# Edge-biased attention, relational graph convolution and gated residual with layer norms

A Trainium2 kernel in raw Bass, and a series of changes to it. Each change is traced through the code, then its result is given.

The weights pass through a four-slot ring as 144 units: `sync` loads `raw`, `scalar` copies the high part into `w_hi`, and `gpsimd` (`vector` for the first and the last unit) writes the remainder into `w_lo`. `tensor` forms each weight product as three matmuls over high and low parts, and `raw_loaded`, `hi_split`, `lo_split` and `unit_done` pace the ring. `vector` builds one-hot rows from the edge lists, `tensor` turns them into edge counts, and a flag, `stands`, selects a general counting path. Attention, a residual with a norm, the relation sums, a gate and a final norm follow, with tiles moving through eight PSUM banks. Every order between engines is a semaphore count.

## The inputs

The reference program's inputs, by name, type and shape:

~~~text
x: float32 [384, 1024]
src: int32 [6528]
dst: int32 [6528]
edge_type_5: int32 [6528]
edge_type_8: int32 [6528]
L0_gnn_edge_type_weights: float32 [4]
L0_gnn_wq: float32 [1024, 1024]
L0_gnn_bq: float32 [1024]
L0_gnn_wk: float32 [1024, 1024]
L0_gnn_bk: float32 [1024]
L0_gnn_wv: float32 [1024, 1024]
L0_gnn_bv: float32 [1024]
L0_gnn_wiq: float32 [1024, 1024]
L0_gnn_biq: float32 [1024]
L0_gnn_wik: float32 [1024, 1024]
L0_gnn_bik: float32 [1024]
L0_gnn_wiv: float32 [1024, 1024]
L0_gnn_biv: float32 [1024]
L0_gnn_wo: float32 [1024, 1024]
L0_gnn_bo: float32 [1024]
L1_gnn_weight: float32 [8, 1024, 1024]
L1_gnn_root: float32 [1024, 1024]
L1_gnn_bias: float32 [1024]
L1_gnn_w_gate: float32 [2048, 1024]
L1_gnn_b_gate: float32 [1024]
~~~

## The kernel

This version passes the check below. Parts that the changes do not touch are left out, as marked.

~~~python
import concourse.bass as bass
from concourse import mybir
from contextlib import ExitStack
F32 = mybir.dt.float32
F32R = mybir.dt.float32r
BF16 = mybir.dt.bfloat16
F16 = mybir.dt.float16
I32 = mybir.dt.int32
ALU = mybir.AluOpType
ACT = mybir.ActivationFunctionType
AX = mybir.AxisListType
P = 128
N = 384
NT = N // P
D = 1024
KT = D // P
H = 16
DH = D // H
E = 6528
EC = E // P
R = 8
EPS = 1e-5
HALF = 512
UNIT = KT * P
RING = 4
U_F1 = 0
U_F2 = 3 * KT
U_V2 = 5 * KT
U_WO = 6 * KT
U_ROOT = 7 * KT
U_REL = 8 * KT
U_GX = U_REL + R * KT
U_GU = U_GX + KT
UNITS = U_GU + KT
XC = 4
WARM_UP = 28
KEY_PIECES = 4
OH = 3
DIGIT_BITS = 3
DIGIT_SLOTS = 4
DIGIT_LIMIT = float(2 ** (DIGIT_BITS * R))
HALVES = ((0, 27), (27, EC))
FIELD = 4096
FIELD_BITS = 12
ABSENT = -1e30
SCORE_SCALE = 1.0 / (DH ** 0.5)
def build(nc, x_nat, x_t, edges, keys_src, keys_dst, type_w, bias_f, bo, bias, b_gate, weights, out):
    ctx = ExitStack()
    with ctx:
        base = nc.sbuf_base
        base = (base + 31) // 32 * 32
        place = [base]
        def region(size):
            at = place[0]
            place[0] += (size + 31) // 32 * 32
            return at
        def sb(name, cols, dt, at=None, parts=P):
            size = cols * (2 if dt in (BF16, F16) else 4)
            if at is None:
                at = region(size)
            return nc.alloc_sbuf_tensor_at(name, [parts, cols], dt, offset=at)
        raw = sb("raw", RING * UNIT, F32)
        w_hi = sb("w_hi", RING * UNIT, F32R)
        w_lo = sb("w_lo", RING * UNIT, F32R)
        ACTS = KT * N
        z1 = region(2 * 3 * ACTS * 4)
# ... lines 67 to 97 left out
        KEYS = E // KEY_PIECES
# ... lines 99 to 133 left out
        C_SRC, C_DST, C_CODE, C_REL = (i * EC for i in range(4))
# ... lines 135 to 154 left out
        bank = [ctx.enter_context(nc.psum_tensor(f"bank{i}", [P, HALF], F32)) for i in range(8)]
        def sem(name):
            return ctx.enter_context(nc.semaphore(name))
# ... lines 158 to 239 left out
        def used_after(n):
            half, p = divmod(n, 4)
            return 2 * EC + 4 * sum(b - a for a, b in HALVES[:half]) + (p + 1) * (HALVES[half][1] - HALVES[half][0])
        MASK_GROUPS = (0, 0, 0, 2, 2, 2, 2, 0)
        MASK_BEFORE_K2 = sum(MASK_GROUPS)
        assert (MASK_BEFORE_K2 + KT + 1) * OH == EC
        CNT_BANKS = 4
        def turned(t, half):
            return bank[(4 if t == 2 else 6) + half][:, :].rearrange("p (k n) -> p k n", k=KT // 2)
        def x1t_tile(x1t, t, half):
            return x1t[:, half * (ACTS // 2):(half + 1) * (ACTS // 2)]\
                .rearrange("p (k n) -> p k n", k=KT // 2)[:, :, t * P:(t + 1) * P]
        block = ctx.enter_context(nc.Block())
        @block.sync
        def _(sp):
            for c in range(XC):
                s = slice(c * ACTS // XC, (c + 1) * ACTS // XC)
                sp.dma_start(xt_raw[:, s], x_t[:, s]).then_inc(x_loaded[c], 16)
                if c == 0:
                    sp.dma_start(raw[:, 0:UNIT], weights[0]).then_inc(raw_loaded[0], 16)
            for j in range(1, RING):
                sp.dma_start(raw[:, j * UNIT:(j + 1) * UNIT], weights[j]).then_inc(raw_loaded[j], 16)
            sp.dma_start(bias_col[:, :], bias_f).then_inc(small_loaded, 16)
            sp.dma_start(erow_i[:, :], edges).then_inc(small_loaded, 16)
            sp.dma_start(tw[:, :], type_w.partition_broadcast(P)).then_inc(small_loaded, 16)
            def load(u, j):
                sp.wait_ge(lo_split, u - RING + 1)
                sp.dma_start(raw[:, j * UNIT:(j + 1) * UNIT],
                             weights[bass.ds(u, 1)].rearrange("a p n -> (a p) n")).then_inc(raw_loaded[j], 16)
            for u in range(RING, RING + 2 * KEY_PIECES):
                load(u, u % RING)
                c, half = divmod(u - RING, 2)
                piece = slice(c * E // KEY_PIECES, (c + 1) * E // KEY_PIECES)
                if half == 0:
                    sp.dma_start(key_src[:, piece], keys_src[piece].partition_broadcast(P)).then_inc(keys_loaded[c], 16)
                else:
                    sp.dma_start(key_dst[c][:, :], keys_dst[piece].partition_broadcast(P)).then_inc(keys_loaded[c], 16)
            with sp.Fori(2 + 2 * KEY_PIECES // RING - 1, U_WO // RING + 1) as i:
                for j in range(RING):
                    load(i * RING + j, j)
            sp.wait_ge(score_done, H * NT)
            sp.dma_start(x1[:, :], x_nat).then_inc(xres_loaded, 16)
            sp.wait_ge(logit_made, H * NT)
            sp.dma_start(row_bias[:, :], bo.partition_broadcast(P)).then_inc(bo_loaded, 16)
            with sp.Fori(U_WO // RING + 1, U_REL // RING) as i:
                for j in range(RING):
                    load(i * RING + j, j)
            sp.wait_ge(xb_made, 1)
            sp.dma_start(row_bias[:, :], bias.partition_broadcast(P)).then_inc(rb_loaded, 16)
            with sp.Fori(U_REL // RING, UNITS // RING) as i:
                for j in range(RING):
                    load(i * RING + j, j)
            sp.wait_ge(u_made, 2 * NT)
            sp.dma_start(row_bias[:, :], b_gate.partition_broadcast(P)).then_inc(bg_loaded, 16)
            for n in range(2 * NT):
                sp.wait_ge(out_made, n + 1)
                sp.dma_start(out[n // 2][:, n % 2 * HALF:(n % 2 + 1) * HALF],
                             result[:, n * HALF:(n + 1) * HALF]).then_inc(stored, 16)
            sp.wait_ge(stored, 16 * 2 * NT)
        @block.gpsimd
        def _(pool):
            g = nc.gpsimd
            g.memset(ident[:, :], 0.0).then_inc(const_made, 1)
            g.memset(ones[:, :], 1.0).then_inc(const_made, 1)
            g.memset(nhalf[:, :], -0.5).then_inc(const_made, 1)
            g.iota(iota_i[:, :], pattern=[[1, N]], base=0, channel_multiplier=0).then_inc(const_made, 1)
            g.iota(erow_s[:, 0:P], pattern=[[0, P]], base=CODE0, channel_multiplier=4).then_inc(const_made, 1)
            pool.wait_ge(const_made, 5)
            g.affine_select(out=ident[:, :], in_=ident[:, :], compare_op=ALU.not_equal, fill=1.0, base=0,
                            pattern=[[-1, P]], channel_multiplier=1).then_inc(const_made, 1)
            g.affine_select(out=later[:, :], in_=ones[:, :], compare_op=ALU.is_gt, fill=0.0, base=0,
                            pattern=[[1, P]], channel_multiplier=-1).then_inc(const_made, 1)
            def split_lo(u, j):
                pool.wait_ge(hi_split, u + 1)
                s = slice(j * UNIT, (j + 1) * UNIT)
                g.tensor_tensor(w_lo[:, s], raw[:, s], w_hi[:, s], ALU.subtract).then_inc(lo_split, 1)
            pool.wait_ge(lo_split, 1)
            for j in range(1, RING):
                split_lo(j, j)
            with pool.Fori(1, U_WO // RING + 1) as i:
                for j in range(RING):
                    split_lo(i * RING + j, j)
            for h in range(H):
                b = h % 3
                pool.wait_ge(rsum, h + 1)
                for t in range(NT):
                    s = slice(t * N, (t + 1) * N)
                    r = sm[:, 12 * b + 9 + t:12 * b + 10 + t]
                    g.tensor_scalar(prob[b][:, s], prob[b][:, s], r, 1.0, ALU.mult, ALU.mult).then_inc(prob_ready, 1)
            with pool.Fori(U_WO // RING + 1, U_ROOT // RING) as i:
                for j in range(RING):
                    split_lo(i * RING + j, j)
            for j in range(RING // 2):
                split_lo(U_ROOT + j, j)
            def inv_std(n):
                pool.wait_ge(var_made, n + 1)
                t = n % NT
                g.tensor_tensor(rstd[:, t:t + 1], vare[:, t:t + 1], nhalf[:, t:t + 1],
                                ALU.pow).then_inc(rstd_made, 1)
            for t in range(NT):
                inv_std(t)
            for j in range(RING // 2, RING):
                split_lo(U_ROOT + j, j)
            with pool.Fori(U_ROOT // RING + 1, UNITS // RING - 1) as i:
                for j in range(RING):
                    split_lo(i * RING + j, j)
            for j in range(RING - 1):
                split_lo(UNITS - RING + j, j)
            for t in range(NT):
                inv_std(NT + t)
        @block.scalar
        def _(act):
            a = nc.scalar
            def split_hi(u, j, i):
                act.wait_ge(raw_loaded[j], 16 * (i + 1))
                s = slice(j * UNIT, (j + 1) * UNIT)
                a.activation(w_hi[:, s], raw[:, s], ACT.Copy).then_inc(hi_split, 1)
            def split_unit(u):
                if u < UNITS:
                    if u >= RING:
                        act.wait_ge(unit_done, u - RING + 1)
                    split_hi(u, u % RING, u // RING)
            for c in range(XC):
                s = slice(c * ACTS // XC, (c + 1) * ACTS // XC)
                act.wait_ge(x_loaded[c], 16)
                a.activation(xt_hi[:, s], xt_raw[:, s], ACT.Copy).then_inc(x_hi, 1)
                if c == 0:
                    split_unit(0)
            for u in range(1, RING):
                split_unit(u)
            act.wait_ge(tw_dve, 1)
            a.activation(tw2[:, :], tw2[:, :], ACT.Exp).then_inc(tw_act, 1)
            act.wait_ge(tw_dve, 2)
            a.activation(tw2[:, :], tw2[:, :], ACT.Ln).then_inc(tw_act, 1)
            def split_next(first_round, j, lead=0):
                act.wait_ge(raw_loaded[j % RING], (first_round + (j - lead) // RING + 2) * 16)
                s = slice(j % RING * UNIT, (j % RING + 1) * UNIT)
                a.activation(w_hi[:, s], raw[:, s], ACT.Copy).then_inc(hi_split, 1)
            with act.Fori(0, 3) as i:
                for j in range(KT):
                    u = i * KT + j
# ... lines 381 to 401 left out
            def softmax(h):
                b = h % 3
                act.wait_ge(negmax, h + 1)
                if h >= 3:
                    act.wait_ge(p_turned, NT * (h - 2))
                for t in range(NT):
                    s = slice((h % 2 * NT + t) * N, (h % 2 * NT + t + 1) * N)
                    a.activation(prob[b][:, t * N:(t + 1) * N], logit[:, s], ACT.Exp, scale=SCORE_SCALE,
                                 bias=sm[:, 12 * b + 3 + t:12 * b + 4 + t],
                                 accum_out=sm[:, 12 * b + 6 + t:12 * b + 7 + t]).then_inc(exp_done, 1)
            def take_pt(h):
                b = h % 2
                for m in range(NT):
                    act.wait_ge(p_turned, NT * h + m + 1)
                    if h >= 2 and m == 0:
                        act.wait_ge(pv_done, h - 1)
                    s = slice((b * NT + m) * N, (b * NT + m + 1) * N)
                    a.activation(pt_hi[:, s], bank[4 + m][:, 0:N], ACT.Copy).then_inc(pt_hi_made, 1)
            def take_o(h):
                act.wait_ge(pv_done, h + 1)
                q = slice(DH * (h % 2), DH * (h % 2) + DH)
                s = slice(h // 2 * N, (h // 2 + 1) * N)
                a.activation(o_hi[q, s], bank[7][q, 0:N], ACT.Identity,
                             bias=bias_col[q, 5 * KT + h // 2:5 * KT + h // 2 + 1]).then_inc(o_hi_made, 1)
# ... lines 426 to 432 left out
            for r in range(R):
# ... lines 434 to 437 left out
                if r < RING:
                    split_unit(U_WO + RING + r)
            act.wait_ge(const_made, 7)
            a.activation(ones_r[:, :], ones[:, :], ACT.Copy).then_inc(ones_made, 1)
            for u in range(U_ROOT, U_ROOT + RING - 1):
                split_unit(u)
            def take_x1t(t):
                for half in range(2):
                    act.wait_ge(x1_turned, 2 * t + half + 1)
                    a.activation(x1t_tile(x1t_hi, t, half), turned(t, half), ACT.Copy).then_inc(x1t_hi_made, 1)
            take_x1t(0)
            act.wait_ge(counted_made, 1)
            stands = act.value_load(counted[0:1, 0:1], min_val=0, max_val=1)
            with act.If(stands == 0):
                for n in range(2 * 4):
                    act.wait_ge(oh_used, OH + used_after(n))
                    for t in range(NT):
                        m = n * NT + t
                        if m >= 2:
                            act.wait_ge(hist_decoded, m - 1)
                        a.activation(both_i[:, (m % 2) * N:(m % 2 + 1) * N], bank[(n % 2) * NT + t][:, 0:N],
                                     ACT.Copy).then_inc(hist_cast, 1)
                act.wait_ge(a_made, 1)
                a.activation(a_hi[:, :], a_cnt[:, :], ACT.Copy).then_inc(a_hi_made, 1)
            for r in range(R):
                act.wait_ge(cnt_summed, r + 1)
                a.activation(rcount[:, r * N:(r + 1) * N], bank[2 + r % CNT_BANKS][:, 0:N],
                             ACT.Copy).then_inc(cnt_taken, 1)
            for t in range(1, NT):
                take_x1t(t)
            for u in range(U_ROOT + RING - 1, U_REL + RING - 1):
                split_unit(u)
                if u == U_ROOT + RING - 1:
                    a.activation(x1h_hi[:, :], x1[:, :], ACT.Copy).then_inc(x1h_hi_made, 1)
            def take_mean(n, k):
                act.wait_ge(mean_scaled, n + 1)
                act.wait_ge(unit_done, n + (U_REL - 1))
                b = k % 2
                a.activation(mean_hi[:, b * N:(b + 1) * N], bank[6 + b][:, 0:N],
                             ACT.Copy).then_inc(mean_hi_made, 1)
            with act.Fori(0, R) as r:
                for k in range(KT):
                    n = r * KT + k
                    take_mean(n, k)
                    act.wait_ge(unit_done, n + U_REL)
                    split_next(r * 2 + U_REL // RING, k + RING - 1, RING)
            act.wait_ge(unit_done, U_GX)
            split_unit(U_GX + RING - 1)
            for k in range(KT):
                act.wait_ge(u_turned, k + 1)
                a.activation(ut_hi[:, k * N:(k + 1) * N], bank[6 + k % 2][:, 0:N],
                             ACT.Copy).then_inc(ut_hi_made, 1)
                if k % 2:
                    split_unit(U_GX + RING + k // 2)
            for t in range(NT):
                s = slice(t * D, (t + 1) * D)
                a.activation(gated[:, s], u_nat[:, s], ACT.Tanh).then_inc(tanh_made, 1)
                split_unit(U_GX + 2 * RING + t)
            for u in range(U_GX + 2 * RING + NT, UNITS):
                split_unit(u)
        @block.vector
        def _(v):
            d = nc.vector
            chained = [0]
            def after(ins):
                chained[0] += 1
                ins.then_inc(dve, 1)
                v.wait_ge(dve, chained[0])
            d.memset(src_oh[:, 0:N], 0.0).then_inc(warm_zeros, 1)
            d.memset(dup_junk[:, :], 0.0).then_inc(f_lo, RING)
            d.memset(sm[:, :], 0.0).then_inc(oh_used, OH)
            d.memset(rstd[:, :], 0.0).then_inc(mean_ready, 1)
            d.memset(dup[:, :], 0.0).then_inc(dup_found, 1)
            for c in range(XC):
                s = slice(c * ACTS // XC, (c + 1) * ACTS // XC)
                v.wait_ge(x_hi, c + 1)
                d.tensor_tensor(xt_lo[:, s], xt_raw[:, s], xt_hi[:, s], ALU.subtract).then_inc(x_ready, 1)
                if c == 0:
                    v.wait_ge(hi_split, 1)
                    d.tensor_tensor(w_lo[:, 0:UNIT], raw[:, 0:UNIT], w_hi[:, 0:UNIT],
                                    ALU.subtract).then_inc(lo_split, 1)
            v.wait_ge(small_loaded, 48)
            v.wait_ge(const_made, 5)
            d.tensor_copy(iota16[:, :], iota_i[:, :]).then_inc(rows_cast, 1)
            d.tensor_copy(erow_f[:, 0:2 * P], erow_i[:, 0:2 * P]).then_inc(rows_cast, 1)
            d.tensor_copy(erow_f[:, 3 * P:4 * P], erow_i[:, 3 * P:4 * P]).then_inc(rows_cast, 1)
            after(d.tensor_scalar(erow_s[:, P:2 * P], erow_i[:, 2 * P:3 * P], 3, None, ALU.add))
            after(d.tensor_scalar(erow_s[:, 2 * P:3 * P], erow_s[:, P:2 * P], 3, None, ALU.bitwise_and))
            after(d.tensor_tensor(erow_s[:, P:2 * P], erow_s[:, 2 * P:3 * P], erow_s[:, 0:P], ALU.add))
            d.tensor_scalar(erow_f[:, 2 * P:3 * P].bitcast(I32), erow_s[:, P:2 * P], 23, None,
                            ALU.logical_shift_left).then_inc(rows_cast, 1)
            after(d.tensor_scalar(tw3[:, :], tw[:, :], -1.0, None, ALU.mult))
            d.tensor_tensor(tw2[:, :], tw[:, :], tw3[:, :], ALU.min).then_inc(tw_dve, 1)
# ... lines 531 to 536 left out
            after(d.tensor_scalar(tw[:, :], tw3[:, :], 1.0 / SCORE_SCALE, None, ALU.mult))
            v.wait_ge(cols_turned, 4)
            after(d.tensor_copy(cols[:, :], bank[7][:, 0:4 * EC]))
            after(d.scalar_tensor_tensor(key_col[:, :], cols[:, C_SRC:C_SRC + EC], float(N),
# ... lines 541 to 544 left out
            def take_tile(u, j):
                v.wait_ge(f_hi, u + 1)
                d.scalar_tensor_tensor(t1_lo[:, bass.ds(u * N, N)], bank[j % RING][:, 0:N],
                                       bias_col[:, bass.ds(u, 1)], t1_hi[:, bass.ds(u * N, N)],
                                       ALU.add, ALU.subtract).then_inc(f_lo, 1)
            def make_keys(c):
                v.wait_ge(keys_loaded[c], 2 * 16)
                s = slice(c * E // KEY_PIECES, (c + 1) * E // KEY_PIECES)
                after(d.scalar_tensor_tensor(key_row[:, s], key_src[:, s], float(N), key_dst[c][:, :],
                                             ALU.mult, ALU.add))
# ... lines 555 to 557 left out
            def find_later(c):
                v.wait_ge(dup_found, c + 1)
                d.scalar_tensor_tensor(dup_junk[:, :], key_row[:, bass.ds(c * P, P)],
                                       key_col[:, bass.ds(c, 1)], later[:, :],
                                       ALU.is_equal, ALU.mult, accum_out=dup[:, bass.ds(c, 1)])\
                 .then_inc(dup_found, 1)
            def one_hots(c, n, slot, w, w_at):
                v.wait_ge(oh_used, n + 1)
                s = slice(slot * N, (slot + 1) * N)
                d.tensor_scalar(src_oh[:, s], iota16[:, :], cols[:, bass.ds(c + C_SRC, 1)], None,
                                ALU.is_equal).then_inc(oh_ready, 1)
                d.tensor_scalar(dst_oh[:, s], iota16[:, :], cols[:, bass.ds(c + C_DST, 1)],
                                w[:, bass.ds(c + w_at, 1)], ALU.is_equal, ALU.mult).then_inc(oh_ready, 1)
            def tile_and_chunks(u, c0, j):
                for c in range(OH):
                    one_hots(c0 + c, c0 + c, c, power8, 0)
                take_tile(u, j)
                for c in range(OH):
                    find_later(c0 + c)
# ... lines 577 to 589 left out
            def take_tile2(u, j):
                v.wait_ge(f_hi, u + (U_F2 + 1))
                d.scalar_tensor_tensor(t2_lo[:, bass.ds(u * N, N)], bank[j % RING][:, 0:N],
                                       bias_col[:, bass.ds(u + U_F2, 1)],
                                       t2_hi[:, bass.ds(u * N, N)],
                                       ALU.add, ALU.subtract).then_inc(f_lo, 1)
            for j in range(KT):
                if j == 2:
# ... lines 598 to 634 left out
            def take_v_lo(n):
                s = slice(n * HALF, (n + 1) * HALF)
                v.wait_ge(v_hi, n + 1)
                d.tensor_tensor(v2_lo[:, s], bank[n][:, :], v2_hi[:, s],
                                ALU.subtract).then_inc(v_ready, 1)
            def logits(h):
                b = h % 3
# ... lines 642 to 653 left out
            def sums(h):
                b = h % 3
                v.wait_ge(exp_done, NT * (h + 1))
                d.reciprocal(sm[:, 12 * b + 9:12 * b + 12], sm[:, 12 * b + 6:12 * b + 9]).then_inc(rsum, 1)
            def take_pt_lo(h):
                b = h % 2
                for m in range(NT):
                    v.wait_ge(pt_hi_made, NT * h + m + 1)
                    s = slice((b * NT + m) * N, (b * NT + m + 1) * N)
                    d.tensor_tensor(pt_lo[:, s], bank[4 + m][:, 0:N], pt_hi[:, s],
                                    ALU.subtract).then_inc(pt_ready, 1)
            def take_o_lo(h):
                v.wait_ge(o_hi_made, h + 1)
                q = slice(DH * (h % 2), DH * (h % 2) + DH)
                s = slice(h // 2 * N, (h // 2 + 1) * N)
                d.scalar_tensor_tensor(o_lo[q, s], bank[7][q, 0:N], bias_col[q, 5 * KT + h // 2:5 * KT + h // 2 + 1],
                                       o_hi[q, s], ALU.add, ALU.subtract).then_inc(o_ready, 1)
            for n in range(4):
                take_v_lo(n)
# ... lines 673 to 699 left out
            def row_stats(t, half, src):
                after(d.bn_stats(stats[:, 12 * t + 6 * half:12 * t + 6 * half + 6],
                                 src[:, t * D + half * HALF:t * D + (half + 1) * HALF]))
            def norm_stats(t):
                after(d.bn_aggr(mv[:, 2 * t:2 * t + 2], stats[:, 12 * t:12 * t + 12]))
                d.tensor_scalar(vare[:, t:t + 1], mv[:, 2 * t + 1:2 * t + 2], EPS, None,
                                ALU.add).then_inc(var_made, 1)
            def apply_norm(t):
                v.wait_ge(rstd_made, t + 1)
                s = slice(t * D, (t + 1) * D)
                d.tensor_scalar(x1[:, s], x1[:, s], mv[:, 2 * t:2 * t + 1], rstd[:, t:t + 1],
                                ALU.subtract, ALU.mult).then_inc(x1_made, 1)
            def take_x1t_lo(t):
                for half in range(2):
                    v.wait_ge(x1t_hi_made, 2 * t + half + 1)
                    d.tensor_tensor(x1t_tile(x1t_lo, t, half), turned(t, half), x1t_tile(x1t_hi, t, half),
                                    ALU.subtract).then_inc(x1t_ready, 1)
            for t in range(NT):
                if t < NT - 1:
                    v.wait_ge(wo_summed, t + 1)
                else:
                    v.wait_ge(unit_done, U_ROOT)
                for half in range(2):
                    s = slice(t * D + half * HALF, t * D + (half + 1) * HALF)
                    d.tensor_tensor(x1[:, s], bank[2 * t + half][:, :], x1[:, s], ALU.add).then_inc(res_made, 1)
                v.wait_ge(res_made, 2 * (t + 1))
                for half in range(2):
# ... lines 727 to 737 left out
            def general_counts():
                waited = [0]
                def then(ins):
                    waited[0] += 1
                    ins.then_inc(general, 1)
                    v.wait_ge(general, waited[0])
# ... lines 744 to 766 left out
                for n in range(8):
                    half, p = divmod(n, 4)
                    c0, c1 = HALVES[half]
                    with v.Fori(0, (c1 - c0) // OH) as i:
                        for j in range(OH):
                            one_hots(i * OH + (c0 + j), i * OH + (used + j), j, w_rel, p * EC)
                    used += c1 - c0
                    if n >= 1:
                        decode(n - 1)
                decode(7)
                d.memset(dup_junk[:, 0:1], 0.0).then_inc(a_made, 1)
                v.wait_ge(a_hi_made, 1)
                d.tensor_tensor(a_lo[:, :], a_cnt[:, :], a_hi[:, :], ALU.subtract).then_inc(a_ready, 1)
            v.wait_ge(counted_made, 1)
            stands = v.value_load(counted[0:1, 0:1], min_val=0, max_val=1)
            with v.If(stands == 0):
                general_counts()
            for t in range(1, NT):
                take_x1t_lo(t)
            v.wait_ge(x1h_hi_made, 1)
            d.tensor_tensor(x1h_lo[:, :], x1[:, :], x1h_hi[:, :], ALU.subtract).then_inc(x1h_ready, 1)
            v.wait_ge(cnt_taken, R)
            after(d.tensor_scalar(rcount[:, :], rcount[:, :], 1.0, None, ALU.max))
            d.reciprocal(rcount[:, :], rcount[:, :]).then_inc(rc_made, 1)
            v.wait_ge(rc_made, 1)
            with v.Fori(0, R) as r:
                for k in range(KT):
                    n = r * KT + (k + 1)
                    b = k % 2
                    v.wait_ge(agg_done, n)
                    d.tensor_tensor(bank[6 + b][:, 0:N], bank[6 + b][:, 0:N], rcount[:, bass.ds(r * N, N)],
                                    ALU.mult).then_inc(mean_scaled, 1)
                    v.wait_ge(mean_hi_made, n)
                    d.tensor_tensor(mean_lo[:, b * N:(b + 1) * N], bank[6 + b][:, 0:N],
                                    mean_hi[:, b * N:(b + 1) * N], ALU.subtract).then_inc(mean_ready, 1)
            v.wait_ge(rb_loaded, 16)
            for n in range(2 * NT):
                if n // 2 < NT - 1:
                    v.wait_ge(u_summed, n // 2 + 1)
                else:
                    v.wait_ge(unit_done, U_GX)
                s = slice(n * HALF, (n + 1) * HALF)
                d.tensor_tensor(u_nat[:, s], bank[n][:, :], row_bias[:, (n % 2) * HALF:(n % 2 + 1) * HALF],
                                ALU.add).then_inc(u_made, 1)
            for k in range(KT):
                v.wait_ge(ut_hi_made, k + 1)
                s = slice(k * N, (k + 1) * N)
                d.tensor_tensor(ut_lo[:, s], bank[6 + k % 2][:, 0:N], ut_hi[:, s],
                                ALU.subtract).then_inc(ut_ready, 1)
            v.wait_ge(unit_done, U_GX)
            after(d.tensor_tensor(x1[:, :], x1h_hi[:, :], x1h_lo[:, :], ALU.add))
            v.wait_ge(bg_loaded, 16)
            for t in range(NT):
                s = slice(t * D, (t + 1) * D)
                v.wait_ge(tanh_made, t + 1)
                after(d.tensor_tensor(gated[:, s], gated[:, s], x1[:, s], ALU.subtract))
                after(d.tensor_tensor(fixed[:, s], gated[:, s], row_bias[:, :], ALU.mult))
                after(d.scalar_tensor_tensor(fixed[:, s], x1[:, s], 2.0, fixed[:, s], ALU.mult, ALU.add))
            v.wait_ge(hi_split, UNITS)
            v.wait_ge(lo_split, UNITS - 1)
            s = slice((RING - 1) * UNIT, RING * UNIT)
            d.tensor_tensor(w_lo[:, s], raw[:, s], w_hi[:, s], ALU.subtract).then_inc(lo_split, 1)
            for t in range(NT):
                for half in range(2):
                    s = slice(t * D + half * HALF, t * D + (half + 1) * HALF)
                    v.wait_ge(z_summed, 2 * t + half + 1)
                    after(d.tensor_tensor(result[:, s], bank[2 * t + half][:, :], gated[:, s], ALU.mult))
                    after(d.tensor_tensor(result[:, s], result[:, s], fixed[:, s], ALU.add))
                    row_stats(t, half, result)
                norm_stats(t)
                s = slice(t * D, (t + 1) * D)
                v.wait_ge(rstd_made, NT + t + 1)
                for half in range(2):
                    s = slice(t * D + half * HALF, t * D + (half + 1) * HALF)
                    d.tensor_scalar(result[:, s], result[:, s], mv[:, 2 * t:2 * t + 1], rstd[:, t:t + 1],
                                    ALU.subtract, ALU.mult).then_inc(out_made, 1)
        @block.tensor
        def _(pe):
            mm = nc.tensor.matmul
            def three(dst, l_hi, l_lo, r_hi, r_lo, start, stop):
                mm(dst, l_hi, r_hi, start=start, stop=False)
                mm(dst, l_hi, r_lo, start=False, stop=False)
                return mm(dst, l_lo, r_hi, start=False, stop=stop)
            def f_unit(u, j, src_hi, src_lo, at, piecewise=False, halfway=None):
                pe.wait_ge(lo_split, u + 1)
                for k in range(KT):
                    if halfway and k == KT // 2:
                        halfway()
                    if piecewise and k % (KT // XC) == 0:
                        pe.wait_ge(x_ready, k // (KT // XC) + 1)
                    w = slice((j % RING) * UNIT + k * P, (j % RING) * UNIT + (k + 1) * P)
                    m = bass.ds(at + k * N, N)
                    last = three(bank[j % RING][:, 0:N], w_hi[:, w], w_lo[:, w], src_hi[:, m], src_lo[:, m],
                                 k == 0, k == KT - 1)
                last.then_inc(unit_done, 1)
            pe.wait_ge(warm_zeros, 1)
            with pe.Fori(0, WARM_UP // 4):
                for _ in range(4):
                    mm(bank[7][:, 0:N], src_oh[:, 0:P], src_oh[:, 0:N], start=True, stop=True)
            pe.wait_ge(f_lo, 1)
            f_unit(0, 0, xt_hi, xt_lo, 0, piecewise=True)
            pe.wait_ge(rows_cast, 4)
            pe.wait_ge(const_made, 7)
            for n in range(4):
                nc.tensor.transpose(bank[7][:, n * EC:(n + 1) * EC], erow_f[:, n * P:(n + 1) * P],
                                    ident[0:EC, 0:EC]).then_inc(cols_turned, 1)
            for j in range(1, KT):
                pe.wait_ge(f_lo, j + 1)
                f_unit(j, j, xt_hi, xt_lo, 0)
            def chunk(n, slot, start, stop, first=4):
                pe.wait_ge(oh_ready, (n + 1) * 2)
                m = slice(slot * N, (slot + 1) * N)
                for t in range(NT):
                    last = mm(bank[first + t][:, 0:N], src_oh[:, slot * N + t * P:slot * N + (t + 1) * P],
                              dst_oh[:, m], start=start, stop=stop)
                last.then_inc(oh_used, 1)
            for j in range(RING):
                pe.wait_ge(f_lo, KT + j + 1)
                f_unit(KT + j, j, xt_hi, xt_lo, 0)
                for c in range(OH):
                    chunk(j * OH + c, c, j == 0 and c == 0, False)
            with pe.Fori(1, 2 * KT // RING) as i:
                for j in range(RING):
                    pe.wait_ge(f_lo, i * RING + (KT + j + 1))
                    f_unit(i * RING + (KT + j), j, xt_hi, xt_lo, 0)
                    for c in range(OH):
                        chunk(i * (RING * OH) + (j * OH + c), c, False, False)
            pe.wait_ge(f_lo, U_F2 + RING - KT)
            for j in range(KT):
                pe.wait_ge(f_lo, U_F2 + j + 1)
                groups = [range(g * OH, (g + 1) * OH) for g in range(sum(MASK_GROUPS[:j]), sum(MASK_GROUPS[:j + 1]))]
                def mask_chunks():
                    for n in groups.pop(0):
                        if n == 0:
                            pe.wait_ge(digits_saved, NT)
                        chunk(EC + n, n % OH, n == 0, False)
# ... lines 903 to 906 left out
                if groups:
                    mask_chunks()
            with pe.Fori(0, KT // RING) as i:
                for j in range(RING):
                    pe.wait_ge(f_lo, i * RING + (U_F2 + KT + j + 1))
# ... lines 912 to 941 left out
            def weigh_v(h):
                b = h % 2
                if h >= 1:
                    pe.wait_ge(o_ready, h)
                for m in range(NT):
                    pe.wait_ge(pt_ready, NT * h + m + 1)
                    sv = slice(m * D + h // 2 * P, m * D + (h // 2 + 1) * P)
                    s = slice((b * NT + m) * N, (b * NT + m + 1) * N)
                    last = three(bank[7][:, 0:N], v2_hi[:, sv], v2_lo[:, sv], pt_hi[:, s], pt_lo[:, s],
                                 m == 0, m == NT - 1)
                last.then_inc(pv_done, 1)
            def n_tile(w0, l_hi, l_lo, at, t, start, stop):
                s = slice(at + t * P, at + (t + 1) * P)
                for half in range(2):
                    w = slice(w0 + half * HALF, w0 + (half + 1) * HALF)
                    last = three(bank[2 * t + half][:, :], l_hi[:, s], l_lo[:, s], w_hi[:, w],
                                 w_lo[:, w], start, stop)
                return last
            def n_unit(u, l_hi, l_lo, k, start, stop, wait_tile=None, at=0):
                pe.wait_ge(lo_split, u + 1)
                for t in range(NT):
                    if wait_tile:
                        wait_tile(t)
                    last = n_tile(u % RING * UNIT, l_hi, l_lo, at + k * N, t, start, stop)
                last.then_inc(unit_done, 1)
            for t in range(NT):
# ... lines 968 to 971 left out
                for k in range(2):
                    if t == 0:
                        pe.wait_ge(lo_split, U_V2 + k + 1)
                    last = n_tile(k * UNIT, t1_hi, t1_lo, 2 * ACTS + k * N, t, k == 0, False)
                    if t == NT - 1:
# ... lines 977 to 982 left out
            for t in range(NT):
                for k in range(KT - 2, KT):
                    if t == 0:
                        pe.wait_ge(lo_split, U_V2 + k + 1)
                    last = n_tile(k % RING * UNIT, t1_hi, t1_lo, 2 * ACTS + k * N, t, False, k == KT - 1)
                    if t == NT - 1 and k < KT - 1:
                        last.then_inc(unit_done, 1)
                last.then_inc(v_summed if t < NT - 1 else unit_done, 1)
            for i in range(H + 4):
                if i < H:
                    scores(i)
                else:
                    k = i - H
                    pe.wait_ge(logit_made, NT * H)
                    pe.wait_ge(o_ready, 2 * k + 2)
                    pe.wait_ge(lo_split, U_WO + k + 1)
                    n_tile(k * UNIT, o_hi, o_lo, k * N, 0, k == 0, False)
                if 3 <= i < H + 3:
# ... lines 1001 to 1006 left out
            for k in range(4):
                n_tile(k * UNIT, o_hi, o_lo, k * N, 2, k == 0, False).then_inc(unit_done, 1)
            for k in range(4, KT - 2):
                pe.wait_ge(o_ready, 2 * k + 2)
                n_unit(U_WO + k, o_hi, o_lo, k, False, False)
            pe.wait_ge(o_ready, H)
            for t in range(NT):
                for k in range(KT - 2, KT):
                    if t == 0:
                        pe.wait_ge(lo_split, U_WO + k + 1)
                    last = n_tile(k % RING * UNIT, o_hi, o_lo, k * N, t, False, k == KT - 1)
                    if t == NT - 1 and k < KT - 1:
# ... lines 1019 to 1023 left out
            def turn_x1(t):
                pe.wait_ge(x1_made, t + 1)
                for half in range(2):
                    for q in range(KT // 2):
                        k = half * (KT // 2) + q
                        last = nc.tensor.transpose(turned(t, half)[:, q, :], x1[:, t * D + k * P:t * D + (k + 1) * P],
                                                   ident[:, :])
                    last.then_inc(x1_turned, 1)
# ... lines 1032 to 1034 left out
            def count(r, with_lo):
                if r >= CNT_BANKS:
                    pe.wait_ge(cnt_taken, r - CNT_BANKS + 1)
                dst = bank[2 + r % CNT_BANKS][:, 0:N]
                for t in range(NT):
                    m = slice((r * NT + t) * N, (r * NT + t + 1) * N)
                    last = mm(dst, ones_r[:, :], a_hi[:, m], start=t == 0, stop=t == NT - 1 and not with_lo)
                if with_lo:
                    for t in range(NT):
                        m = slice((r * NT + t) * N, (r * NT + t + 1) * N)
                        last = mm(dst, ones_r[:, :], a_lo[:, m], start=False, stop=t == NT - 1)
                last.then_inc(cnt_summed, 1)
# ... lines 1047 to 1069 left out
            for t in range(NT):
# ... lines 1071 to 1079 left out
                for k in range(2):
                    if t == 0:
                        pe.wait_ge(lo_split, U_ROOT + k + 1)
                    last = n_tile(k * UNIT, x1t_hi, x1t_lo, k * N, t, k == 0, False)
                    if t == NT - 1:
# ... lines 1085 to 1087 left out
            def sum_edges(k, at, with_lo):
                dst = bank[6 + k % 2][:, 0:N]
                for s_ in range(NT):
                    s = slice(s_ * D + k * P, s_ * D + (k + 1) * P)
                    m = slice(at + s_ * N, at + (s_ + 1) * N) if isinstance(at, int) else bass.ds(at + s_ * N, N)
                    mm(dst, x1h_hi[:, s], a_hi[:, m], start=s_ == 0, stop=False)
                    if with_lo:
                        mm(dst, x1h_hi[:, s], a_lo[:, m], start=False, stop=False)
                    last = mm(dst, x1h_lo[:, s], a_hi[:, m], start=False, stop=s_ == NT - 1)
                last.then_inc(agg_done, 1)
            def relations(with_lo):
                def aggregate(n, k, at):
                    pe.wait_ge(mean_ready, n)
                    sum_edges(k, at, with_lo)
                def weigh_mean(n, k):
                    pe.wait_ge(mean_ready, n + 2)
                    pe.wait_ge(lo_split, n + (U_REL + 1))
                    for t in range(NT):
                        last = n_tile(k % RING * UNIT, mean_hi, mean_lo, k % 2 * N, t, False, False)
                    last.then_inc(unit_done, 1)
# ... lines 1108 to 1120 left out
                for t in range(NT):
                    for k in range(KT - 2, KT):
                        if t == 0:
                            pe.wait_ge(mean_ready, n0 + k + 2)
                            pe.wait_ge(lo_split, n0 + k + U_REL + 1)
                        last = n_tile(k % RING * UNIT, mean_hi, mean_lo, k % 2 * N, t, False, k == KT - 1)
                        if t == NT - 1 and k < KT - 1:
                            last.then_inc(unit_done, 1)
                    last.then_inc(u_summed if t < NT - 1 else unit_done, 1)
            pe.wait_ge(x1h_ready, 1)
            with pe.If(stands == 0):
                relations(True)
# ... lines 1133 to 1148 left out
            for n in range(2 * NT):
                t, half = divmod(n, 2)
                for k in range(KT - RING, KT):
                    if n == 0:
                        pe.wait_ge(lo_split, U_GU + k + 1)
                    l = slice(k * N + t * P, k * N + (t + 1) * P)
                    w = slice(k % RING * UNIT + half * HALF, k % RING * UNIT + (half + 1) * HALF)
# ... lines 1156 to 1158 left out
def kernel(**inputs):
# ... lines 1160 to 1166 left out
    def f_order(w):
        return w.reshape(kt, p, kt, p).transpose(0, 3, 2, 1).reshape(kt, p, d)
    def n_order(w):
        return w.reshape(kt, p, d)
# ... lines 1171 to 1188 left out
    args = [nc.dram_tensor(k, v.shape, mybir.dt.from_np(v.dtype), kind="ExternalInput").ap()
            for k, v in arrays.items()]
    out = nc.dram_tensor("out_dram", (nt, p, d), mybir.dt.float32, kind="ExternalOutput").ap()
# ... lines 1192 to 1195 left out
~~~

## The check

Each version is built for the chip and then run in the instruction-level simulator with its race detector on. The run must end, and the outputs must be finite and agree with the reference within bounds. A version can fail by a data race (a PSUM bank conflict among them), a semaphore race, a deadlock, NaN or inf, wrong values, a read of memory that it has not written, or a refusal by the build. The simulator fills memory that was never written with NaN and refuses most reads of bytes that still belong to an earlier tile.

## Change 1, to the kernel above

~~~diff
--- before.py
+++ after.py
@@ -33,7 +33,7 @@
 U_GU = U_GX + KT
 UNITS = U_GU + KT
 XC = 4
-WARM_UP = 28
+WARM_UP = 20
 KEY_PIECES = 4
 OH = 3
 DIGIT_BITS = 3
@@ -286,11 +286,14 @@
                     load(i * RING + j, j)
             sp.wait_ge(xb_made, 1)
             sp.dma_start(row_bias[:, :], bias.partition_broadcast(P)).then_inc(rb_loaded, 16)
-            with sp.Fori(U_REL // RING, UNITS // RING) as i:
+            with sp.Fori(U_REL // RING, U_GU // RING) as i:
                 for j in range(RING):
                     load(i * RING + j, j)
             sp.wait_ge(u_made, 2 * NT)
             sp.dma_start(row_bias[:, :], b_gate.partition_broadcast(P)).then_inc(bg_loaded, 16)
+            with sp.Fori(U_GU // RING, UNITS // RING) as i:
+                for j in range(RING):
+                    load(i * RING + j, j)
             for n in range(2 * NT):
                 sp.wait_ge(out_made, n + 1)
                 sp.dma_start(out[n // 2][:, n % 2 * HALF:(n % 2 + 1) * HALF],
@@ -492,8 +495,7 @@
             for t in range(NT):
                 s = slice(t * D, (t + 1) * D)
                 a.activation(gated[:, s], u_nat[:, s], ACT.Tanh).then_inc(tanh_made, 1)
-                split_unit(U_GX + 2 * RING + t)
-            for u in range(U_GX + 2 * RING + NT, UNITS):
+            for u in range(U_GX + 2 * RING, UNITS):
                 split_unit(u)
         @block.vector
         def _(v):
@@ -865,14 +867,15 @@
                     mm(bank[7][:, 0:N], src_oh[:, 0:P], src_oh[:, 0:N], start=True, stop=True)
             pe.wait_ge(f_lo, 1)
             f_unit(0, 0, xt_hi, xt_lo, 0, piecewise=True)
-            pe.wait_ge(rows_cast, 4)
-            pe.wait_ge(const_made, 7)
-            for n in range(4):
-                nc.tensor.transpose(bank[7][:, n * EC:(n + 1) * EC], erow_f[:, n * P:(n + 1) * P],
-                                    ident[0:EC, 0:EC]).then_inc(cols_turned, 1)
             for j in range(1, KT):
                 pe.wait_ge(f_lo, j + 1)
                 f_unit(j, j, xt_hi, xt_lo, 0)
+                if j == 2:
+                    pe.wait_ge(rows_cast, 4)
+                    pe.wait_ge(const_made, 7)
+                    for n in range(4):
+                        nc.tensor.transpose(bank[7][:, n * EC:(n + 1) * EC], erow_f[:, n * P:(n + 1) * P],
+                                            ident[0:EC, 0:EC]).then_inc(cols_turned, 1)
             def chunk(n, slot, start, stop, first=4):
                 pe.wait_ge(oh_ready, (n + 1) * 2)
                 m = slice(slot * N, (slot + 1) * N)
~~~

The change shortens the warm-up, moves the `cols_turned` transposes behind the `f_unit` call for `j == 2`, queues the `U_GU` loads behind the `b_gate` load, and puts the last `split_unit` calls after the `Tanh` loop. Two things are to be checked: whether `cols_turned` can reach 4 before `tensor` needs an `f_lo` count that waits on it, and whether `u_made` can reach `2 * NT` without any `U_GU` unit.

`vector` waits for `cols_turned` at 4 before copying `bank[7]` into `cols`, and its `take_tile` increments of `f_lo` follow that copy. The memset of `dup_junk` has already put `f_lo` at `RING` = 4. `tensor` asks for 2, 3 and 4 before `j` = 1, 2 and 3, so the first count that depends on `cols_turned` is 5, at `j` = 4. The transposes now stand ahead of `j` = 3. `rows_cast` reaches 4 ahead of `vector`'s `cols_turned` wait, `gpsimd` makes `const_made` 7 before any split, and these units write banks 0 to 3 only.

`u_made` reaches 6 from `rb_loaded`, `u_summed` and `unit_done` at `U_GX` = 128, which is units 0 to 127. Before that wait `sync` loads through unit 135, whose load needs `lo_split` 132. That needs unit 131 split, which `scalar` does after `unit_done` 128. Units 136 to 143 are nowhere in this chain. `Tanh` now waits for none of them, and `b_gate` overwrites `row_bias` only after all six additions that read it.

Verdict: it passes the check.

Result: the version passed the check.

## Change 2, on top of change 1

~~~diff
--- before.py
+++ after.py
@@ -343,11 +343,9 @@
                 inv_std(t)
             for j in range(RING // 2, RING):
                 split_lo(U_ROOT + j, j)
-            with pool.Fori(U_ROOT // RING + 1, UNITS // RING - 1) as i:
+            with pool.Fori(U_ROOT // RING + 1, UNITS // RING) as i:
                 for j in range(RING):
                     split_lo(i * RING + j, j)
-            for j in range(RING - 1):
-                split_lo(UNITS - RING + j, j)
             for t in range(NT):
                 inv_std(NT + t)
         @block.scalar
@@ -470,7 +468,7 @@
                 take_x1t(t)
             for u in range(U_ROOT + RING - 1, U_REL + RING - 1):
                 split_unit(u)
-                if u == U_ROOT + RING - 1:
+                if u == U_ROOT + RING:
                     a.activation(x1h_hi[:, :], x1[:, :], ACT.Copy).then_inc(x1h_hi_made, 1)
             def take_mean(n, k):
                 act.wait_ge(mean_scaled, n + 1)
~~~

The change runs the last `split_lo` loop on `gpsimd` through all `UNITS` units and moves the `x1h_hi` copy on `scalar` one `split_unit` later. Two things are to be checked: whether the wait on `unit_done` now ahead of `x1h_hi_made` can be met without `x1h_ready`, and whether the last unit's slot of `w_lo` is written by one engine only, with one `lo_split` increment.

`split_unit(U_ROOT + RING)` is unit 60 and waits for `unit_done` at 57, so that count now stands ahead of `x1h_hi_made`. The 57th unit is `U_ROOT` = 56, whose `n_tile` calls take `x1t_hi` and `x1t_lo` and stand in `tensor` ahead of `pe.wait_ge(x1h_ready, 1)`. `scalar` has called `take_x1t` for all tiles by then, and `vector` calls `take_x1t_lo` for tiles 1 and 2 ahead of its own `x1h_hi_made` wait. No circle forms here.

The `gpsimd` loop now runs `i` from 15 to 35, which is units 60 to 143. Its last `split_lo` waits for `hi_split` 144, writes slot 3 of `w_lo` and increments `lo_split`. `vector` still waits for `hi_split` 144 and `lo_split` 143, then writes the same slot and increments again. Unit 0 by `vector` and units 1 to 142 by `gpsimd` make 143, so that count does not cover the write of unit 143.

Two engines write the same bytes unordered, and `lo_split` ends at 145. Both subtract the same operands, so either order stores the same difference; what is broken is the check's race rule.

Verdict: it fails with a data race.

Result: the version failed with a data race.

~~~text
RaceCondition: Single-core race (core 0)
WRITE(w_lo_51) without proper synchronization with prior op WRITE(w_lo_51) which is Pool instruction #206, but this WRITE is only synchronized with Pool instructions through #205.
Prior Instruction I-532 :  PL TensorTensor wait:S[hi_split]>=R[Pool_tmp_529] out=[dt.float32r@w_lo_51_set+3072:[[4096, 128], [1, 1024]]] in=[dt.float32@raw_49_set+3072:[[4096, 128], [1, 1024]], dt.float32r@w_hi_50_set+3072:[[4096, 128], [1, 1024]]] op=AluOpType.subtract  update:S[lo_split]++1
Current Instruction I-3872 : DVE TensorTensor wait:S[lo_split]>=143 out=[dt.float32r@w_lo_51_set+3072:[[4096, 128], [1, 1024]]] in=[dt.float32@raw_49_set+3072:[[4096, 128], [1, 1024]], dt.float32r@w_hi_50_set+3072:[[4096, 128], [1, 1024]]] op=AluOpType.subtract  update:S[lo_split]++1
~~~

## Change 3, on top of change 1

~~~diff
--- before.py
+++ after.py
@@ -790,6 +790,8 @@
             v.wait_ge(cnt_taken, R)
             after(d.tensor_scalar(rcount[:, :], rcount[:, :], 1.0, None, ALU.max))
             d.reciprocal(rcount[:, :], rcount[:, :]).then_inc(rc_made, 1)
+            v.wait_ge(x1h_hi_made, 1)
+            d.tensor_tensor(x1h_lo[:, :], x1[:, :], x1h_hi[:, :], ALU.subtract).then_inc(x1h_ready, 1)
             v.wait_ge(rc_made, 1)
             with v.Fori(0, R) as r:
                 for k in range(KT):
@@ -824,10 +826,6 @@
                 after(d.tensor_tensor(gated[:, s], gated[:, s], x1[:, s], ALU.subtract))
                 after(d.tensor_tensor(fixed[:, s], gated[:, s], row_bias[:, :], ALU.mult))
                 after(d.scalar_tensor_tensor(fixed[:, s], x1[:, s], 2.0, fixed[:, s], ALU.mult, ALU.add))
-            v.wait_ge(hi_split, UNITS)
-            v.wait_ge(lo_split, UNITS - 1)
-            s = slice((RING - 1) * UNIT, RING * UNIT)
-            d.tensor_tensor(w_lo[:, s], raw[:, s], w_hi[:, s], ALU.subtract).then_inc(lo_split, 1)
             for t in range(NT):
                 for half in range(2):
                     s = slice(t * D + half * HALF, t * D + (half + 1) * HALF)
~~~

The change adds a subtraction into `x1h_lo`, with an `x1h_ready` increment, after the reciprocal of `rcount`, and removes the `vector` engine's `w_lo` split of the last unit. Two things are to be checked: whether every write of `x1h_lo` is finished before `x1h_ready` lets `sum_edges` read it, and whether `lo_split` reaches `UNITS` with the last unit's `w_lo` written.

`vector`'s existing subtraction into `x1h_lo` brings `x1h_ready` to 1, and `tensor` passes `pe.wait_ge(x1h_ready, 1)` on that count. `vector` then waits for `cnt_taken` 8, runs the max and the reciprocal, and the added line writes all of `x1h_lo` a second time. `sum_edges` reads `x1h_lo` in its last product. The `mean_ready` increments of `vector`'s following loop cannot hold the first `sum_edges` back, because that loop begins by waiting for `agg_done` 1, which the first `sum_edges` itself supplies.

So the second write and that read are unordered, which is a data race. The rewritten values are equal, since `x1` and `x1h_hi` are unchanged; the check's race rule is broken all the same.

`lo_split` holds a second fault. Unit 0 by `vector` and units 1 to 142 by `gpsimd` give 143, while `tensor` waits for `U_GU + k + 1` = 144 at `k` = 7, and nothing writes unit 143's `w_lo`. That wait would never be met, but it stands after the relations, so the race is met first.

Verdict: it fails with a data race.

Result: the version failed with a data race.

~~~text
RaceCondition: Single-core race (core 0)
READ(x1h_lo_68) without proper synchronization with prior op WRITE(x1h_lo_68) which is DVE instruction #589, but this READ is only synchronized with DVE instructions through #586.
Prior Instruction I-3759 : DVE TensorTensor wait:S[x1h_hi_made]>=1 out=[dt.float32r@x1h_lo_68_set:[[3072, 128], [1, 3072]]] in=[dt.float32@x1_91_set:[[3072, 128], [1, 3072]], dt.float32r@x1h_hi_67_set:[[3072, 128], [1, 3072]]] op=AluOpType.subtract  update:S[x1h_ready]++1
Current Instruction I-7465 :  PE Matmult out=[dt.float32@bank6_set:[[512, 128], [1, 384]]] in=[dt.float32r@a_hi_85_set:[[9216, 128], [1, 384]], dt.float32r@x1h_lo_68_set:[[3072, 128], [1, 128]]] start_tensor_calc=False stop_tensor_calc=False tile_size=(128, 128) tile_position=(0, 0) 
~~~

## Change 4, to the kernel above

~~~diff
--- before.py
+++ after.py
@@ -788,6 +788,8 @@
             v.wait_ge(cnt_taken, R)
             after(d.tensor_scalar(rcount[:, :], rcount[:, :], 1.0, None, ALU.max))
             d.reciprocal(rcount[:, :], rcount[:, :]).then_inc(rc_made, 1)
+            v.wait_ge(x1h_hi_made, 1)
+            d.tensor_tensor(x1h_lo[:, :], x1[:, :], x1h_hi[:, :], ALU.subtract).then_inc(x1h_ready, 1)
             v.wait_ge(rc_made, 1)
             with v.Fori(0, R) as r:
                 for k in range(KT):
@@ -822,10 +824,6 @@
                 after(d.tensor_tensor(gated[:, s], gated[:, s], x1[:, s], ALU.subtract))
                 after(d.tensor_tensor(fixed[:, s], gated[:, s], row_bias[:, :], ALU.mult))
                 after(d.scalar_tensor_tensor(fixed[:, s], x1[:, s], 2.0, fixed[:, s], ALU.mult, ALU.add))
-            v.wait_ge(hi_split, UNITS)
-            v.wait_ge(lo_split, UNITS - 1)
-            s = slice((RING - 1) * UNIT, RING * UNIT)
-            d.tensor_tensor(w_lo[:, s], raw[:, s], w_hi[:, s], ALU.subtract).then_inc(lo_split, 1)
             for t in range(NT):
                 for half in range(2):
                     s = slice(t * D + half * HALF, t * D + (half + 1) * HALF)
~~~

The change removes the `vector` engine's `w_lo` subtraction and `lo_split` increment for the last unit, and adds a subtraction into `x1h_lo` with an `x1h_ready` increment before the `rc_made` wait. Two things are to be checked: whether another engine supplies the last `w_lo` slot and the `lo_split` count that `tensor` waits for, and whether no write of `x1h_lo` can overlap the reads in `sum_edges`.

`gpsimd` splits units 1 to 142: its last loop ends at unit 139, and `RING - 1` = 3 further calls follow. With unit 0 on `vector`, `lo_split` comes to 143. `tensor`'s closing loop waits for `U_GU + k + 1`, which is 144 at `k` = 7. No other engine supplies that count, and slot 3 of `w_lo` still holds unit 139, so `tensor` would stay parked there. That loop stands behind the relations, and an earlier fault is met first.

`x1h_lo` now has two writes on `vector`. The first brings `x1h_ready` to 1; the second follows `cnt_taken` 8, the max and the reciprocal, and brings it to 2. `pe.wait_ge(x1h_ready, 1)` opens at the first. The first `sum_edges` then reads `x1h_lo` and signals `agg_done` 1, and `vector` reaches its wait for that signal only after issuing the second write. No increment of that later loop can therefore order the read behind the second write.

The read races with the rewrite. Both writes store `x1` minus `x1h_hi`, so the values are equal; the check's race rule is broken all the same.

Verdict: it fails with a data race.

Result: the version failed with a data race.

~~~text
RaceCondition: Single-core race (core 0)
READ(x1h_lo_68) without proper synchronization with prior op WRITE(x1h_lo_68) which is DVE instruction #589, but this READ is only synchronized with DVE instructions through #586.
Prior Instruction I-3714 : DVE TensorTensor wait:S[x1h_hi_made]>=1 out=[dt.float32r@x1h_lo_68_set:[[3072, 128], [1, 3072]]] in=[dt.float32@x1_91_set:[[3072, 128], [1, 3072]], dt.float32r@x1h_hi_67_set:[[3072, 128], [1, 3072]]] op=AluOpType.subtract  update:S[x1h_ready]++1
Current Instruction I-7420 :  PE Matmult out=[dt.float32@bank6_set:[[512, 128], [1, 384]]] in=[dt.float32r@a_hi_85_set:[[9216, 128], [1, 384]], dt.float32r@x1h_lo_68_set:[[3072, 128], [1, 128]]] start_tensor_calc=False stop_tensor_calc=False tile_size=(128, 128) tile_position=(0, 0) 
~~~
